# A change to a kernel

A Trainium2 kernel in Tile for eight cores. Each change is traced through the code before it is run; then its result is given, and at the end why.

## The inputs

From the reference program:

~~~python
kernel_name = 'mk_vit_tower_d2_tok_img512_r4_68f498'
~~~

The reference program's inputs, by name, type and shape, before any split over the cores:

~~~text
x: bfloat16 [64, 3, 64, 64]
L0_tok_W: bfloat16 [128, 768]
L0_tok_b: bfloat16 [128]
L0_attn_W_in: bfloat16 [512, 128]
L0_attn_b_in: bfloat16 [512]
L0_attn_W_out: bfloat16 [128, 256]
L0_attn_b_out: bfloat16 [128]
L0_ffn_Wg: bfloat16 [128, 8]
L0_ffn_W1: bfloat16 [8, 128, 128]
L0_ffn_b1: bfloat16 [8, 128]
L0_ffn_W2: bfloat16 [8, 128, 128]
L0_ffn_b2: bfloat16 [8, 128]
L0_ffn_gamma: bfloat16 [8, 128]
L0_ffn_beta: bfloat16 [8, 128]
L1_attn_Wq: bfloat16 [8, 128, 128]
L1_attn_bq: bfloat16 [8, 128]
L1_attn_Wk: bfloat16 [8, 128, 128]
L1_attn_bk: bfloat16 [8, 128]
L1_attn_Wv: bfloat16 [8, 128, 128]
L1_attn_bv: bfloat16 [8, 128]
L1_attn_Wo: bfloat16 [1024, 128]
L1_ffn_gate_w: bfloat16 [8, 128]
L1_ffn_biases: bfloat16 [8]
L1_ffn_w1: bfloat16 [8, 128, 256]
L1_ffn_w3: bfloat16 [8, 128, 256]
L1_ffn_w2: bfloat16 [8, 256, 128]
L1_ffn_sw1: bfloat16 [128, 256]
L1_ffn_sw3: bfloat16 [128, 256]
L1_ffn_sw2: bfloat16 [256, 128]
~~~

## The kernel

This version passes the check below.

~~~python
import math
import concourse.bass as bass
import concourse.tile as tile
from concourse import mybir
BF = mybir.dt.bfloat16
F32 = mybir.dt.float32
ALU = mybir.AluOpType
ACT = mybir.ActivationFunctionType
AX = mybir.AxisListType
PS = bass.MemoryType.PSUM
CORES = ("core_a", "core_b", "hbm")
def input_shard_spec():
    return {
        "x": (CORES, None, None, None),
        "L1_attn_Wq": (CORES, None, None),
        "L1_attn_bq": (CORES, None),
        "L1_attn_Wk": (CORES, None, None),
        "L1_attn_bk": (CORES, None),
        "L1_attn_Wv": (CORES, None, None),
        "L1_attn_bv": (CORES, None),
        "L1_attn_Wo": (CORES, None),
    }
def kernel(tc, ins, outs):
    nc = tc.nc
    ins = {k: v[tuple(slice(None) for _ in v.shape)] for k, v in ins.items()}
    outs = [v[tuple(slice(None) for _ in v.shape)] for v in outs]
    class InOrder:
        def __init__(self, eng):
            self.eng = eng
        def __getattr__(self, name):
            f = getattr(self.eng, name)
            def call(*a, **k):
                r = f(*a, **k)
                return tc.keep_in_program_order(r) if hasattr(r, "ins") else r
            return call
    PE, DVE, SC, GP = InOrder(nc.tensor), InOrder(nc.vector), InOrder(nc.scalar), InOrder(nc.gpsimd)
    from contextlib import ExitStack
    with ExitStack() as es:
        wp = es.enter_context(tc.tile_pool(name="wp", bufs=1))
        sp = es.enter_context(tc.tile_pool(name="sp", bufs=2))
        pres = es.enter_context(tc.tile_pool(name="pres", bufs=1, space=PS))
        ptp = es.enter_context(tc.tile_pool(name="ptp", bufs=2, space=PS))
        pa = es.enter_context(tc.tile_pool(name="pa", bufs=4, space=PS))
        def W(shape, dt, name):
            return wp.tile(shape, dt, name=name)
        MM = lambda out, lhsT, rhs, start=False, stop=False: PE.matmul(
            out, lhsT, rhs, start=start, stop=stop, skip_group_check=True)
        x96 = W([96, 1024], BF, "x96")
        xs = ins["x"].rearrange("b c (i p) w -> (b c i) (p w)", p=16)
        nc.sync.dma_start(x96[:, 0:512], xs[:, 0:512])
        nc.scalar.dma_start(x96[:, 512:1024], xs[:, 512:1024])
        tokW = W([128, 768], BF, "tokW")
        nc.sync.dma_start(tokW[:], ins["L0_tok_W"])
        SC.preload_act_table_set("natural_log_exp_and_others")
        tokb = W([1, 128], BF, "tokb")
        nc.sync.dma_start(tokb[:], ins["L0_tok_b"].unsqueeze(0))
        Win = W([128, 4, 128], BF, "Win")
        nc.sync.dma_start(Win[:], ins["L0_attn_W_in"].rearrange("(c p) d -> p c d", p=128))
        bin_ = W([1, 512], BF, "bin_")
        nc.sync.dma_start(bin_[:], ins["L0_attn_b_in"].unsqueeze(0))
        Wout = W([128, 256], BF, "Wout")
        nc.sync.dma_start(Wout[:], ins["L0_attn_W_out"])
        bout = W([1, 128], BF, "bout")
        nc.sync.dma_start(bout[:], ins["L0_attn_b_out"].unsqueeze(0))
        qkv = {}
        for n in ("Wq", "Wk", "Wv"):
            t = W([128, 128], BF, n)
            nc.sync.dma_start(t[:], ins["L1_attn_" + n][0])
            qkv[n] = t
        Wo = W([128, 128], BF, "Wo")
        nc.sync.dma_start(Wo[:], ins["L1_attn_Wo"])
        Wg = W([128, 8], BF, "Wg")
        nc.sync.dma_start(Wg[:], ins["L0_ffn_Wg"])
        W1 = W([128, 8, 128], BF, "W1")
        nc.sync.dma_start(W1[:], ins["L0_ffn_W1"].rearrange("e d h -> d e h"))
        W2 = W([128, 8, 128], BF, "W2")
        nc.sync.dma_start(W2[:], ins["L0_ffn_W2"].rearrange("e h d -> h e d"))
        def ident(t):
            GP.memset(t[:], 0.0)
            GP.affine_select(out=t[:], in_=t[:], compare_op=ALU.not_equal, fill=1.0, base=0,
                             pattern=[[-1, 128]], channel_multiplier=1)
        idb = W([128, 128], BF, "idb")
        ident(idb)
        idf = W([128, 128], F32, "idf")
        ident(idf)
        zt = W([128, 512], BF, "zt")
        DVE.memset(zt[:], 0.0)
        junk = pres.tile([128, 512], F32, name="junk")
        def warm(n, w=512):
            for _ in range(n):
                MM(junk[:, 0:w], zt[:, 0:128], zt[:, 0:w], start=True, stop=True)
        warm(4)
        warm(1, 256)
        ones = W([1, 256], BF, "ones")
        DVE.memset(ones[:], 1.0)
        nq = W([128, 1], F32, "nq")
        DVE.memset(nq[:], -0.25)
        ga = W([128, 256], F32, "ga")
        DVE.memset(ga[:], 0.0)
        bqv = W([1, 256], BF, "bqv")
        GP.dma_start(bqv[:, 0:128], ins["L1_attn_bq"])
        GP.dma_start(bqv[:, 128:256], ins["L1_attn_bv"])
        oh = W([8, 8, 128], BF, "oh")
        GP.memset(oh[:], 0.0)
        GP.affine_select(out=oh[:], in_=oh[:], compare_op=ALU.not_equal, fill=1.0, base=0,
                         pattern=[[-1, 8], [0, 128]], channel_multiplier=1)
        b1 = W([8, 128], BF, "b1")
        GP.dma_start(b1[:], ins["L0_ffn_b1"])
        b2 = W([1, 8, 128], BF, "b2")
        GP.dma_start(b2[:], ins["L0_ffn_b2"].unsqueeze(0))
        gam = W([8, 128], BF, "gam")
        GP.dma_start(gam[:], ins["L0_ffn_gamma"])
        bet = W([8, 128], BF, "bet")
        GP.dma_start(bet[:], ins["L0_ffn_beta"])
        gw = W([8, 128], BF, "gw")
        GP.dma_start(gw[:], ins["L1_ffn_gate_w"])
        gbias = W([1, 8], BF, "gbias")
        GP.dma_start(gbias[:], ins["L1_ffn_biases"].unsqueeze(0))
        def transp(srcs, pool=ptp, tag="tp"):
            pt = pool.tile([128, len(srcs), 128], BF, name="pt", tag=tag)
            for i, s in enumerate(srcs):
                PE.transpose(pt[:, i, 0:s.shape[0]], s, idb[0:s.shape[0], 0:s.shape[0]])
            return pt
        xr = W([96, 2, 4, 8, 16], BF, "xr")
        xT = W([128, 2, 3, 128], BF, "xT")
        WT = W([128, 6, 128], BF, "WT")
        xv = x96[:].rearrange("p (h y j z) -> p h j y z", h=2, y=8, j=4)
        res = pres.tile([128, 128], F32, name="res")
        px = []
        for hh in range(2):
            DVE.tensor_copy(xr[:, hh], xv[:, hh])
            px.append(pa.tile([128, 4, 96], BF, name="px", tag="a"))
            for j in range(4):
                PE.transpose(px[hh][:, j, :], xr[:, hh, j].rearrange("p y z -> p (y z)"), idb[0:96, 0:96])
        for hh in range(2):
            d = xT[:, hh].rearrange("p c (b i j) -> p c b i j", b=8, i=4)
            SC.copy(d, px[hh][:].rearrange("p j (b c i) -> p c b i j", b=8, c=3))
        pt = [transp([tokW[:, i * 128:(i + 1) * 128] for i in (3 * h, 3 * h + 1, 3 * h + 2)]) for h in range(2)]
        DVE.tensor_copy(WT[:, 0:3], pt[0][:])
        DVE.tensor_copy(WT[:, 3:6], pt[1][:])
        MM(res[:], ones[:, 0:128], tokb[:], start=True)
        for k in range(6):
            MM(res[:], xT[:, k % 2, k // 2, :], WT[:, k, :], stop=(k == 5))
        pwin = transp([Win[:, i, :] for i in range(4)], pa, "a")
        bin2 = W([1, 512], BF, "bin2")
        DVE.tensor_scalar(bin2[:, 0:256], bin_[:, 0:256], 2.0, None, ALU.mult)
        WinT = W([128, 4, 128], BF, "WinT")
        SC.mul(WinT[:, 0:2], pwin[:, 0:2], 2.0)
        pto = transp([Wout[:, i * 128:(i + 1) * 128] for i in range(2)], pa, "a")
        RT = 1e5 ** 0.5
        def rsqrt(out, var, bias=0.0):
            l = sp.tile([128, 1], F32, name="lnv")
            SC.activation(l[:], var, ACT.Ln, scale=1e5, bias=1.0)
            SC.activation(out, l[:], ACT.Exp, scale=-0.5, bias=bias)
        def diags(out, col):
            GP.affine_select(out=out[:], in_=col.unsqueeze(2).broadcast_to([128, 8, 128]), compare_op=ALU.is_equal,
                             fill=0.0, base=0, pattern=[[0, 8], [-1, 128]], channel_multiplier=1)
        def layernorm(n, src, want_lo=True, fill=None, mid=None):
            st = sp.tile([128, 6], F32, name="st" + n)
            DVE.bn_stats(st[:], src)
            if fill:
                fill()
            mv = sp.tile([128, 2], F32, name="mv" + n)
            DVE.bn_aggr(mv[:], st[:])
            rs = sp.tile([128, 1], F32, name="rs" + n)
            xc = sp.tile([128, 128], F32, name="xc" + n)
            rsqrt(rs[:], mv[:, 1:2])
            DVE.tensor_scalar(xc[:], src, mv[:, 0:1], RT, ALU.subtract, ALU.mult)
            xh = sp.tile([128, 128], BF, name="xh" + n)
            DVE.tensor_scalar(xh[:], xc[:], rs[:], None, ALU.mult)
            pt = ptp.tile([128, 128], BF, name="ptx", tag="tp")
            PE.transpose(pt[:], xh[:], idb[:])
            if mid:
                mid()
            if want_lo:
                xl = sp.tile([128, 128], BF, name="xl" + n)
                DVE.scalar_tensor_tensor(xl[:], xc[:], rs[:], xh[:], ALU.mult, ALU.subtract)
            hi = sp.tile([128, 128], BF, name="hi" + n)
            DVE.tensor_copy(hi[:], pt[:])
            lo = None
            if want_lo:
                pt = ptp.tile([128, 128], BF, name="ptl", tag="tp")
                PE.transpose(pt[:], xl[:], idb[:])
                lo = sp.tile([128, 128], BF, name="lo" + n)
                DVE.tensor_copy(lo[:], pt[:])
            return hi, lo
        pg = pa.tile([128, 256], F32, name="pg", tag="a")
        ph = pa.tile([128, 256], F32, name="ph", tag="a")
        for c in (2, 3, 0, 1):
            o = (ph if c < 2 else pg)[:, (c % 2) * 128:(c % 2 + 1) * 128]
            MM(o, (bin2 if c < 2 else bin_)[:, c * 128:(c + 1) * 128], ones[:, 0:128], start=(c % 2 == 0))
        MM(ph[:], ones[:, 0:128], ones[:])
        warm(2)
        def fold_transposes():
            nonlocal pqkv
            SC.copy(WinT[:, 2:4], pwin[:, 2:4])
            SC.preload_act_table_set("exp_and_others")
            pqkv = pa.tile([128, 4, 128], BF, name="pqkv", tag="a")
            for i, n in enumerate(("Wq", "Wk", "Wv")):
                PE.transpose(pqkv[:, i, :], qkv[n][:], idb[:])
            for i in range(2):
                PE.transpose(pqkv[:, 3, 2 * i:2 * i + 1], bqv[:, 128 * i:128 * i + 128], idb[0:1, 0:1])
        pqkv = None
        hi, lo = layernorm("1", res[:], mid=fold_transposes)
        for t in (hi, lo):
            for c in range(4):
                o = (ph if c < 2 else pg)[:, (c % 2) * 128:(c % 2 + 1) * 128]
                MM(o, WinT[:, c, :], t[:], stop=(t is lo))
        MM(res[:], ones[:, 0:128], bout[:])
        qkvT = W([128, 3, 128], BF, "qkvT")
        DVE.tensor_copy(qkvT[:], pqkv[:, 0:3])
        bT = W([128, 2, 1], BF, "bT")
        DVE.tensor_copy(bT[:], pqkv[:, 3, 0:4:2].unsqueeze(2))
        pAM = pa.tile([128, 258], F32, name="pAM", tag="a")
        MM(pAM[:, 0:128], qkvT[:, 0, :], qkvT[:, 1, :], start=True)
        MM(pAM[:, 128:129], qkvT[:, 1, :], bT[:, 0, :], start=True)
        MM(pAM[:, 129:257], qkvT[:, 2, :], Wo[:], start=True)
        MM(pAM[:, 257:258], Wo[:], bT[:, 1, :], start=True, stop=True)
        warm(3)
        pH = [pa.tile([128, 4, 128], F32, name="pH", tag="a") for _ in range(2)]
        for i in range(2):
            MM(pH[i][:], b1[:], oh[:, 4 * i:4 * i + 4, :], start=True)
        th = sp.tile([128, 256], F32, name="th")
        SC.activation(th[:], ph[:], ACT.Tanh, scale=0.25, bias=nq[:])
        tg = sp.tile([128, 256], F32, name="tg")
        SC.activation(tg[:], pg[:], ACT.Tanh, scale=0.5)
        WoutT = W([128, 2, 128], F32, "WoutT")
        SC.mul(WoutT[:], pto[:], 0.25)
        SC.activation(ga[:].rearrange("p (s t) -> p s t", t=16)[:, :, 1:], tg[:].rearrange("p (s t) -> p s t", t=16)[:, :, 1:],
                      ACT.Copy, scale=-0.5, bias=0.5)
        mineA = W([128, 258], BF, "mineA")
        SC.mul(mineA[:, 0:129], pAM[:, 0:129], 128.0 ** -0.5)
        SC.copy(mineA[:, 129:258], pAM[:, 129:258])
        w1 = W([128, 9, 256], BF, "w1")
        GP.tensor_copy(w1[:, 7:9, 0:1], mineA[:, 256:258].unsqueeze(2))
        nc.sync.dma_start(w1[:, 8, :], ins["L1_ffn_sw1"])
        nc.sync.dma_start(w1[:, 0:8, :], ins["L1_ffn_w1"].rearrange("e d h -> d e h"))
        w3 = W([128, 9, 256], BF, "w3")
        GP.tensor_copy(w3[:, 7:9, 0:1], mineA[:, 256:258].unsqueeze(2))
        nc.sync.dma_start(w3[:, 8, :], ins["L1_ffn_sw3"])
        nc.sync.dma_start(w3[:, 0:8, :], ins["L1_ffn_w3"].rearrange("e d h -> d e h"))
        w2 = W([128, 9, 2, 128], BF, "w2")
        nc.sync.dma_start(w2[:, 8], ins["L1_ffn_sw2"].rearrange("(h c) d -> h c d", c=2))
        nc.sync.dma_start(w2[:, 0:8], ins["L1_ffn_w2"].rearrange("e (h c) d -> h e c d", c=2))
        SC.preload_act_table_set("natural_log_exp_and_others")
        u = sp.tile([128, 256], F32, name="u")
        gb = sp.tile([128, 256], F32, name="gb")
        H = [sp.tile([128, 128], F32, name="H%d" % c) for c in range(2)]
        sl = [slice(0, 128), slice(128, 256)]
        for c in range(2):
            DVE.scalar_tensor_tensor(u[:, sl[c]], th[:, sl[c]], 1.0, ph[:, sl[c]], ALU.add, ALU.max)
        for c in range(2):
            DVE.scalar_tensor_tensor(gb[:, sl[c]], tg[:, sl[c]], 1.0, u[:, sl[c]], ALU.add, ALU.mult)
        for c in range(2):
            DVE.tensor_tensor_scan(H[c][:], ga[:, sl[c]], gb[:, sl[c]], 0.0, ALU.mult, ALU.add)
            MM(res[:], H[c][:], WoutT[:, c, :], stop=(c == 1))
        bmask = W([128, 8, 16], BF, "bmask")
        GP.memset(bmask[:], 1.0)
        GP.affine_select(out=bmask[:], in_=bmask[:], compare_op=ALU.is_ge, fill=0.0, base=0,
                         pattern=[[-16, 8], [0, 16]], channel_multiplier=1)
        GP.affine_select(out=bmask[:], in_=bmask[:], compare_op=ALU.is_ge, fill=0.0, base=15,
                         pattern=[[16, 8], [0, 16]], channel_multiplier=-1)
        allA = W([128, 8, 258], BF, "allA")
        with tc.collective(replica_groups=[list(range(8))], shared_outs=[allA[:]], sems=1) as cc:
            (recv,) = cc.sems
            cc.remote_dma_broadcast_einops(allA[:], mineA[:], remote_sem=recv, repeat="R p f -> S p R f")
            cc.wait_inc(recv, 16, acquire=[allA[:]])
        YS = (0, 4, 6, 8)
        yof = lambda t, e: t[0][:, e] if e < 4 else t[1][:, e - 4] if e < 6 else t[2][:, e - 6]
        pY = [pa.tile([128, b - a, 128], F32, name="pY", tag="a") for a, b in zip(YS[:2], YS[1:])]
        for i in range(2):
            MM(pY[i][:], ones[:, 0:128], b2[:, YS[i]:YS[i + 1], :], start=True)
        warm(3)
        hi, lo = layernorm("2", res[:])
        pl = ptp.tile([128, 8], F32, name="pl", tag="tp")
        for e in range(8):
            MM(pH[e // 4][:, e % 4, :], W1[:, e, :], hi[:], stop=True)
            if e == 1:
                MM(pl[:], hi[:], Wg[:], start=True)
            if e == 3:
                MM(pl[:], lo[:], Wg[:], stop=True)
        warm(1)
        hT = [W([128, 4, 128], BF, "hT%d" % i) for i in range(2)]
        for i in range(2):
            SC.activation(hT[i][:], pH[i][:], ACT.Relu)
        lg = sp.tile([128, 8], F32, name="lg")
        DVE.tensor_copy(lg[:], pl[:])
        mx = sp.tile([128, 8], F32, name="mx")
        DVE.max(mx[:], lg[:])
        o = [sp.tile([128, 8], BF, name="o%d" % k) for k in range(2)]
        for k in range(2):
            DVE.tensor_tensor(o[k][:], lg[:], mx[:, k:k + 1].broadcast_to([128, 8]), ALU.is_equal)
        o1f = sp.tile([128, 8], F32, name="o1f")
        DVE.tensor_tensor(o1f[:], lg[:], mx[:, 1:2].broadcast_to([128, 8]), ALU.is_equal)
        dm = sp.tile([128, 1], F32, name="dm")
        DVE.tensor_sub(dm[:], mx[:, 1:2], mx[:, 0:1])
        od = [W([128, 8, 128], BF, "od%d" % k) for k in range(2)]
        diags(od[0], o[0][:])
        def od1(e):
            DVE.tensor_scalar(od[1][:, e, :], idb[:], o1f[:, e:e + 1], None, ALU.mult)
        GP.affine_select(out=od[1][:, 4:8], in_=o[1][:, 4:8].unsqueeze(2).broadcast_to([128, 4, 128]),
                         compare_op=ALU.is_equal, fill=0.0, base=0, pattern=[[0, 4], [-1, 128]], channel_multiplier=1)
        for e in range(4):
            od1(e)
        pY.append(pa.tile([128, 2, 128], F32, name="pY", tag="a"))
        for e in range(8):
            MM(yof(pY, e), hT[e // 4][:, e % 4], W2[:, e, :], stop=True)
            if e == 3:
                MM(pY[2][:], ones[:, 0:128], b2[:, 6:8, :], start=True)
        pn = ptp.tile([8, 2, 128], BF, name="pn", tag="tp")
        for k in range(2):
            PE.transpose(pn[:, k, :], o[k][:], idb[:])
        ed = sp.tile([128, 1], F32, name="ed")
        SC.activation(ed[:], dm[:], ACT.Exp)
        YE = [W([128, b - a, 128], BF, "YE%d" % a) for a, b in zip(YS, YS[1:])]
        SC.copy(YE[0][:], pY[0][:])
        ls = sp.tile([128, 1], F32, name="ls")
        SC.activation(ls[:], ed[:], ACT.Ln, bias=1.0)
        SC.copy(YE[1][:], pY[1][:])
        DVE.tensor_copy(YE[2][:], pY[2][:])
        oT = sp.tile([8, 2, 128], BF, name="oT")
        SC.copy(oT[:], pn[:])
        lng = sp.tile([128, 2], F32, name="lng")
        LR = 0.5 * math.log(1e5)
        DVE.tensor_scalar(lng[:, 0:1], ls[:], -1.0, LR, ALU.mult, ALU.add)
        DVE.tensor_scalar(lng[:, 1:2], dm[:], ls[:], LR, ALU.subtract, ALU.add)
        kbm = W([128, 8], BF, "kbm")
        DVE.tensor_copy(kbm[:], allA[:, :, 128])
        g = sp.tile([128, 2], F32, name="g")
        SC.activation(g[:], lng[:], ACT.Exp)
        c0 = sp.tile([128, 8], F32, name="c0")
        DVE.tensor_scalar(c0[:], o[0][:], g[:, 0:1], None, ALU.mult)
        py = [pa.tile([128, 128], F32, name="py", tag="a") for _ in range(2)]
        for e in range(8):
            MM(py[0][:], od[0][:, e, :], yof(YE, e), start=(e == 0), stop=(e == 7))
            if e == 3:
                warm(1, 256)
        pGB = ptp.tile([128, 2, 128], F32, name="pGB", tag="tp")
        for k in range(2):
            MM(pGB[:, k, :], oT[:, k, :], gam[:], start=(k == 0), stop=(k == 1))
        GB = sp.tile([128, 2, 128], F32, name="GB")
        SC.copy(GB[:], pGB[:])
        for e in range(8):
            MM(py[1][:], od[1][:, e, :], yof(YE, e), start=(e == 0), stop=(e == 7))
        oTc = sp.tile([8, 128], BF, name="oTc")
        w = [sp.tile([128, 128], F32, name="w2k") for _ in range(2)]
        mv = [sp.tile([128, 2], F32, name="mv2k") for _ in range(2)]
        a2 = [sp.tile([128, 1], F32, name="a2k") for _ in range(2)]
        st = [sp.tile([128, 6], F32, name="st2k") for _ in range(2)]
        hA = sp.tile([128, 128], F32, name="hA")
        h2 = sp.tile([128, 128], F32, name="h2")
        def slot_w(k):
            DVE.scalar_tensor_tensor(w[k][:], py[k][:], mv[k][:, 0:1], GB[:, k, :], ALU.subtract, ALU.mult)
        DVE.bn_stats(st[0][:], py[0][:])
        oc = sp.tile([128, 8], BF, name="oc")
        DVE.scalar_tensor_tensor(oc[:], o[1][:], g[:, 1:2], c0[:], ALU.mult, ALU.add)
        DVE.bn_aggr(mv[0][:], st[0][:])
        rsqrt(a2[0][:], mv[0][:, 1:2], lng[:, 0:1])
        pc = ptp.tile([8, 128], BF, name="pc", tag="tp")
        PE.transpose(pc[:], oc[:], idb[:])
        SC.mul(oTc[:], pc[:], 1.0 / RT)
        pk = ptp.tile([8, 128], BF, name="pk", tag="tp")
        PE.transpose(pk[:], kbm[:], idb[:])
        kbr = W([8, 128], BF, "kbr")
        MM(res[:], oTc[:], bet[:])
        pgw = ptp.tile([128, 8], BF, name="pgw", tag="tp")
        PE.transpose(pgw[:], gw[:], idb[0:8, 0:8])
        warm(3)
        DVE.bn_stats(st[1][:], py[1][:])
        slot_w(0)
        DVE.bn_aggr(mv[1][:], st[1][:])
        rsqrt(a2[1][:], mv[1][:, 1:2], lng[:, 1:2])
        slot_w(1)
        DVE.scalar_tensor_tensor(hA[:], w[0][:], a2[0][:], res[:], ALU.mult, ALU.add)
        mbs = sp.tile([128, 1], F32, name="mbs")
        DVE.reduce_sum(mbs[:], allA[:, :, 257], AX.X)
        DVE.scalar_tensor_tensor(h2[:], w[1][:], a2[1][:], hA[:], ALU.mult, ALU.add)
        SC.copy(kbr[:], pk[:])
        gwT = W([128, 8], BF, "gwT")
        SC.copy(gwT[:], pgw[:])
        pG = [pa.tile([128, 2, 128], F32, name="pG", tag="a") for _ in range(4)]
        for i in range(4):
            MM(pG[i][:], kbr[:], oh[:, 2 * i:2 * i + 2, :], start=True)
        warm(2)
        mbd = sp.tile([128, 128], BF, name="mbd")
        def vbias():
            DVE.tensor_copy(mbd[:], mbs[:].broadcast_to([128, 128]))
        MM(res[:], idf[:], h2[:], start=True)
        hi, _ = layernorm("3", h2[:], want_lo=False, fill=vbias)
        MM(res[:], mbd[:], idb[:])
        GT = W([128, 8, 8, 16], BF, "GT")
        for i in range(8):
            MM(pG[i // 2][:, i % 2, :], allA[:, i, 0:128], hi[:], stop=True)
        warm(2)
        for i in range(4):
            d = GT[:, :, i * 2:(i + 1) * 2, :].rearrange("p b h q -> p h b q")
            (DVE.tensor_copy if i % 2 == 0 else SC.copy)(d, pG[i][:].rearrange("p h (b q) -> p h b q", b=8))
        Vm = W([128, 8, 128], BF, "Vm")
        pS = ptp.tile([128, 8, 16], F32, name="pS", tag="tp")
        for b in range(8):
            MM(pS[:, b, :], GT[:, b].rearrange("p h q -> p (h q)"), hi[:, b * 16:(b + 1) * 16], start=True, stop=True)
        pV = [pa.tile([128, 4, 128], F32, name="pV", tag="a") for _ in range(2)]
        for hf in range(2):
            MM(pV[hf][:], hi[:], allA[:, hf * 4:(hf + 1) * 4, 129:257], start=True, stop=True)
        warm(4)
        m8 = sp.tile([128, 8], F32, name="m8")
        Sm = sp.tile([128, 8, 16], F32, name="Sm")
        Ex = sp.tile([128, 8, 16], F32, name="Ex")
        s8 = sp.tile([128, 8], F32, name="s8")
        r8 = sp.tile([128, 8], F32, name="r8")
        P = sp.tile([128, 8, 16], BF, name="P")
        halves = [slice(0, 4), slice(4, 8)]
        wide = lambda t, z: t[:, z].unsqueeze(2).broadcast_to([128, 4, 16])
        for z in halves:
            DVE.reduce_max(m8[:, z], pS[:, z], AX.X)
        for z in halves:
            DVE.tensor_sub(Sm[:, z], pS[:, z], wide(m8, z))
            SC.activation(Ex[:, z], Sm[:, z], ACT.Exp)
        for hf in range(2):
            SC.copy(Vm[:, hf * 4:(hf + 1) * 4, :], pV[hf][:])
        for z in halves:
            DVE.reduce_sum(s8[:, z], Ex[:, z], AX.X)
        for z in halves:
            DVE.reciprocal(r8[:, z], s8[:, z])
        for z in halves:
            DVE.tensor_mul(P[:, z], Ex[:, z], wide(r8, z))
        pT = ptp.tile([128, 8, 16], BF, name="pT", tag="tp")
        PE.transpose(pT[:].rearrange("p h q -> p (h q)"), P[:].rearrange("p b k -> p (b k)"), idb[:])
        HS = (0, 5, 8)
        PT = [W([128, b - a, 8, 16], BF, "PT%d" % a) for a, b in zip(HS, HS[1:])]
        for t, a, b in zip(PT, HS, HS[1:]):
            DVE.tensor_mul(t[:], pT[:, a:b, :].unsqueeze(2).broadcast_to([128, b - a, 8, 16]),
                           bmask[:].unsqueeze(1).broadcast_to([128, b - a, 8, 16]))
        for t, a, b in zip(PT, HS, HS[1:]):
            for h in range(a, b):
                MM(res[:], t[:, h - a].rearrange("p b q -> p (b q)"), Vm[:, h, :], stop=(h == 7))
        pl = ptp.tile([128, 16], F32, name="pl4", tag="tp")
        MM(pl[:, 0:8], zt[0:1, 0:128], gbias[:], start=True)
        MM(pl[:, 8:16], ones[:, 0:128], gbias[:])
        warm(5)
        hi, lo = layernorm("4", res[:])
        SC.preload_act_table_set("silu_and_others")
        dg = W([128, 8, 128], BF, "dg")
        EX = [[8], [0], [1, 2], [3, 4], [5, 6], [7]]
        U, V, S, HH, PY, Y = {}, {}, {}, {}, {}, {}
        def up_u(q):
            t = pa.tile([128, 2, 2, 128], F32, name="pu", tag="a")
            U[q] = t[:, 0:len(EX[q])]
            V[q] = t[:, 1:2]
            up(w1, U[q], q)
        def up_v(q):
            if len(EX[q]) == 2:
                V[q] = pa.tile([128, 2, 2, 128], F32, name="pv", tag="a")[:]
            up(w3, V[q], q)
        def up(wt, po, q):
            for i, e in enumerate(EX[q]):
                for c in range(2):
                    MM(po[:, i, c, :], wt[:, e, c:256:2], hi[:], start=True, stop=True)
        def silu(q):
            S[q] = W([128, 2, 2, 128], BF, "su%d" % q)
            SC.activation(S[q][:, 0:len(EX[q])], U[q], ACT.Silu)
        def gate(q):
            n = len(EX[q])
            HH[q] = W([128, 2, 2, 128], BF, "hh%d" % q)
            DVE.tensor_mul(HH[q][:, 0:n], S[q][:, 0:n], V[q])
        def down(q):
            if q:
                PY[q] = (junk[:, 0:128].rearrange("p (i d) -> p i d", i=1) if q == 5 else
                         pa.tile([128, 2, 128], F32, name="pyq", tag="a")[:] if q == 4 else
                         ptp.tile([128, 2, 128], F32, name="pyq", tag="tp")[:])
            for i, e in enumerate(EX[q]):
                for c in range(2):
                    if q == 0:
                        MM(res[:], HH[q][:, i, c, :], w2[:, e, c, :], stop=(c == 1))
                    else:
                        MM(PY[q][:, i, :], HH[q][:, i, c, :], w2[:, e, c, :], start=(c == 0), stop=(c == 1))
        def out(q):
            for i, e in enumerate(EX[q]):
                MM(res[:], dg[:, e, :], Y[q][:, i, :])
        def evac(q, f):
            n = len(EX[q])
            Y[q] = W([128, 2, 128], BF, "Y%d" % q)
            f(Y[q][:, 0:n], PY[q][:, 0:n, :])
        def tiny(n, w=1, dt=F32):
            return sp.tile([128, w], dt, name=n)
        up_u(1)
        up_v(1)
        silu(1)
        MM(pl[:, 0:8], hi[:], gwT[:])
        MM(pl[:, 8:16], hi[:], gwT[:])
        up_u(2)
        silu(2)
        MM(pl[:, 0:8], lo[:], gwT[:])
        MM(pl[:, 8:16], lo[:], gwT[:])
        up_v(2)
        up_u(3)
        lg = tiny("lg4", 16)
        DVE.tensor_copy(lg[:], pl[:])
        gate(1)
        mx = tiny("mx4", 8)
        DVE.max(mx[:], lg[:, 0:8])
        mb = tiny("mb4", 8)
        DVE.max(mb[:], lg[:, 8:16])
        o4 = sp.tile([128, 2, 8], F32, name="o4")
        DVE.tensor_tensor(o4[:], lg[:, 8:16].unsqueeze(1).broadcast_to([128, 2, 8]),
                          mb[:, 0:2].unsqueeze(2).broadcast_to([128, 2, 8]), ALU.is_equal)
        t2 = tiny("t2", 2)
        SC.activation(t2[:], mx[:, 0:2], ACT.Tanh, scale=0.5)
        silu(3)
        up_v(3)
        up_u(4)
        silu(4)
        gate(2)
        tp = tiny("tp2", 2)
        GP.tensor_scalar(tp[:], t2[:], 1.0, 1e-20, ALU.add, ALU.max)
        sm = tiny("sm")
        GP.tensor_tensor(sm[:], tp[:, 0:1], tp[:, 1:2], ALU.add)
        ct = sp.tile([128, 2, 8], F32, name="ct")
        GP.tensor_tensor(ct[:], o4[:], tp[:].unsqueeze(2).broadcast_to([128, 2, 8]), ALU.mult)
        cu = tiny("cu", 8)
        GP.tensor_tensor(cu[:], ct[:, 0, :], ct[:, 1, :], ALU.add)
        cw = tiny("cw", 8, BF)
        rc = tiny("rc")
        DVE.reciprocal(rc[:], sm[:])
        GP.tensor_scalar(cw[:], cu[:], rc[:], None, ALU.mult)
        diags(dg, cw[:])
        gate(3)
        up_v(4)
        down(1)
        evac(1, SC.copy)
        up_u(5)
        up_v(5)
        silu(5)
        down(2)
        gate(4)
        up_u(0)
        up_v(0)
        silu(0)
        evac(2, SC.copy)
        down(3)
        evac(3, SC.copy)
        gate(5)
        gate(0)
        down(4)
        evac(4, SC.copy)
        down(5)
        evac(5, DVE.tensor_copy)
        out(1)
        out(2)
        out(3)
        down(0)
        out(4)
        out(5)
        fin = W([128, 128], BF, "fin")
        SC.copy(fin[:], res[:])
        every = [W([128, 512], BF, "every%d" % z) for z in range(2)]
        with tc.collective(replica_groups=[list(range(8))], shared_outs=[t[:] for t in every], sems=2) as cc:
            for z in range(2):
                cc.remote_dma_broadcast_einops(every[z][:], fin[64 * z:64 * z + 64, :], remote_sem=cc.sems[z],
                                               repeat="R (q s) f -> S (R q) (s f)", sizes={"s": 4})
            for z in range(2):
                cc.wait_inc(cc.sems[z], 16, acquire=[every[z][:]])
        od = outs[0].rearrange("b n d -> (b n) d").rearrange("(r h q s) d -> h r q (s d)", r=8, h=2, s=4)
        for z, eng in enumerate((nc.sync, nc.scalar)):
            eng.dma_start(od[z], every[z][:])
~~~

## The check

Each version is built for the chip and then run in the instruction-level simulator with its race detector on. The run must end, and the outputs must be finite and agree with the reference within bounds. A version can fail by a data race, a semaphore race, a deadlock, NaN or inf, wrong values, a read of memory that it has not written, or a refusal by the build. The simulator fills memory that was never written with NaN and refuses most reads of bytes that still belong to an earlier tile. Tile gives a tile its slot at its first write; tiles of one tag take their slots in the order in which the code first writes them, while other ready work may be reordered; a deadlock over slots is found when the kernel is built. The race detector takes semaphore waits and drains, with what follows from them, as order. Queue order serves between TensorE's matmuls and transposes, except in the row-tile case below; on another engine it does not order a compute instruction's write after an earlier compute instruction's read, whatever the distance. It also counts as data races, when nothing orders them, two engines on one PSUM bank and 32-partition quadrant, reads included; two matmuls from different row tiles of one tiling mode into one bank and quadrant; and two Pool instructions in which different Q7 cores both read or both write the same 16 partitions, the cores being counted from each operand's start partition. A wait on an engine's compute instruction covers its earlier compute instructions. Most reads of SBUF or PSUM bytes last written under another tensor's name are refused, padding included.

## Change 1, to the kernel above

~~~diff
--- before.py
+++ after.py
@@ -2,6 +2,8 @@
 import concourse.bass as bass
 import concourse.tile as tile
 from concourse import mybir
+from concourse import replica_groups as RG
+from concourse.libnrt import PhysicalAddress
 BF = mybir.dt.bfloat16
 F32 = mybir.dt.float32
 ALU = mybir.AluOpType
@@ -553,13 +555,18 @@
         out(5)
         fin = W([128, 128], BF, "fin")
         SC.copy(fin[:], res[:])
-        every = [W([128, 512], BF, "every%d" % z) for z in range(2)]
-        with tc.collective(replica_groups=[list(range(8))], shared_outs=[t[:] for t in every], sems=2) as cc:
-            for z in range(2):
-                cc.remote_dma_broadcast_einops(every[z][:], fin[64 * z:64 * z + 64, :], remote_sem=cc.sems[z],
-                                               repeat="R (q s) f -> S (R q) (s f)", sizes={"s": 4})
-            for z in range(2):
-                cc.wait_inc(cc.sems[z], 16, acquire=[every[z][:]])
-        od = outs[0].rearrange("b n d -> (b n) d").rearrange("(r h q s) d -> h r q (s d)", r=8, h=2, s=4)
-        for z, eng in enumerate((nc.sync, nc.scalar)):
-            eng.dma_start(od[z], every[z][:])
+        gath = nc.dram_tensor("gath", [1024, 128], BF)
+        with tc.collective(replica_groups=[list(range(8))], shared_outs=[gath[:, :]], sems=1) as cc:
+            for arm in tc.SwitchCoreId([mybir.EngineType.Pool], n=128):
+                rank = arm.logical % 8
+                node = arm.logical - rank
+                to = RG.logical_to_physical_core_id(node, arm.node_id_4)
+                pa0 = PhysicalAddress.from_phys(to, node_id=arm.node_id_4)
+                cc.remote_dma(gath[128 * rank:128 * rank + 128, :], fin[:], remote_sem=cc.sems[0],
+                              pid=pa0.pnc, routing_id=pa0.rid,
+                              dma_engine_mask=RG.get_dma_mask_from_physical(int(arm) % 128, to))
+                if rank == 0:
+                    inc = sum(bin(RG.get_dma_mask_from_physical(RG.logical_to_physical_core_id(node + r, arm.node_id_4), to)).count("1")
+                              for r in range(8))
+                    cc.wait_inc(cc.sems[0], inc, acquire=[gath[:, :]])
+        nc.sync.dma_start(outs[0].rearrange("b n d -> (b n) d"), gath[:, :])
~~~

### Trace

1. Hunks in order.
   - Imports: `RG` and `PhysicalAddress` are added. No buffer is touched.
   - Tail: the two SBUF tiles `every0` and `every1` (128 x 512 bf16, 1 KiB per partition each) disappear, as do their two broadcasts, two semaphores, two `wait_inc(..., 16, ...)` calls and the two output DMAs on `nc.sync` and `nc.scalar`.
   - New: a DRAM tensor `gath` [1024, 128] bf16, one collective with `sems=1`, a switch over 128 core ids on the Pool engine, one `remote_dma` per arm, a `wait_inc` only under `if rank == 0`, and one `nc.sync.dma_start` from `gath` to `outs[0]`.
   - No PSUM bank, pool tag or index of the earlier code changes.

2. Shapes. `fin` is `W([128, 128], BF, "fin")`. The destination `gath[128 * rank:128 * rank + 128, :]` is 128 rows of 128.
   - For rank 0 it is rows 0..127, for rank 3 rows 384..511, for rank 7 rows 896..1023. Eight disjoint blocks cover 1024 rows.
   - Each row is 256 bytes, so a block is 32 KiB and `gath` is 256 KiB of DRAM.
   - In the old view, `"(r h q s) d -> h r q (s d)"` with r=8, h=2, q=16, s=4 puts core r's tokens at rows 128r..128r+127. The new flat copy puts row 128r+p at the same place, so row order agrees.

3. Dtypes and engines. The old code wrote bf16 `every` tiles to `outs[0]` from sync and scalar queues, so there was no cast on those queues. The new copy reads bf16 `gath` on `nc.sync` and also needs no cast. DRAM to DRAM is an ordinary DMA, and no PSUM operand reaches Pool: `fin` is in SBUF. Nothing illegal is visible here. The builder's handling of a plain DRAM tensor in `shared_outs`, and of `SwitchCoreId`, is not printed.

4. Who receives? Run the arms.
   - Arm logical 0: `rank = 0`, `node = 0`, `to` is the physical core of logical 0. It sends rows 0..127 to that core.
   - Arm logical 3: `rank = 3`, `node = 3 - 3 = 0`, `to` is again the physical core of logical 0. Rows 384..511 go to logical 0's `gath`.
   - Arm logical 7: `rank = 7`, `node = 0`, same `to`. Rows 896..1023 go there.
   - Arm logical 11 would give rank 3 and node 8, but the group is `list(range(8))`.

   So `to` does not depend on `rank`. Every core issues one transfer and all eight land at logical core 0. `remote_dma` names one `pid` and one `routing_id`; it is not the broadcast that was removed.

5. Does the wait count match? `inc` sums the set bits of the mask from each of the eight source cores to `to`, and each sender uses `dma_engine_mask=RG.get_dma_mask_from_physical(int(arm) % 128, to)`. The sum uses `RG.logical_to_physical_core_id(node + r, arm.node_id_4)` for the source, where the sender uses `int(arm) % 128`. These agree if the arm's integer value is the physical id, which its use with a function named "from_physical" suggests; the definition is not shown. On that reading each transfer adds one per engine in its mask, and the wait requires the whole total. The Trainium skill says that only a full count proves that data has landed, since an intermediate value does not tell which bytes have; here the target is the full sum, so no partial set of senders meets it. No semaphore race is seen.

6. Is the read on core 0 ordered? `cc.wait_inc(cc.sems[0], inc, acquire=[gath[:, :]])` sits in the Pool arm for rank 0, and `nc.sync.dma_start(..., gath[:, :])` follows the collective in the trace. The acquire names the entire tensor read by the sync DMA, so Tile has a dependence to carry from Pool to SP. Core 0 therefore copies complete rows, and its eight source blocks do not overlap.

7. What happens on cores 1..7? Their arm skips the `if rank == 0` body, so they wait for nothing. That alone cannot hang them: the transfers' increments go to core 0's semaphore. The final line, however, lies outside both the switch and any rank test: `nc.sync.dma_start(outs[0].rearrange("b n d -> (b n) d"), gath[:, :])`. Every core runs it on its own `gath`.

8. Could some other line write `gath` on core 1? The tensor is made by `nc.dram_tensor("gath", [1024, 128], BF)` with no external kind. The only write to it is the `remote_dma`, and by step 4 its destination is core 0 for every rank, core 1's own block included. There is no memset and no load into `gath`. Could the name denote one DRAM buffer for all eight cores? The code addresses a specific core with `pid=pa0.pnc, routing_id=pa0.rid`, which makes sense for per-core copies. Even if it were shared, cores 1..7 would read it without a wait. Hence 1024 x 128 never-written elements are copied on seven cores.

9. Effect of that copy. Never-written memory holds NaN in the simulator, and the DMA reads it on cores 1..7. Before the change, the broadcast gave every core both `every` tiles, each core waited for 16 on both semaphores, and each wrote the complete output. There is no output sharding spec in the file that would excuse seven cores from producing the result. Whether the comparison looks at all eight outputs or only the first is not printed; that is the one way out.

10. Removed waits. The two old waits guarded only `every[z]`, which no longer exists. Nothing earlier relied on them: `allA` has its own `recv` wait. `fin` has no later writer, so a sender's outstanding transfer cannot read replaced bytes.

11. Weighing. Core 0's path closes through the full-count wait in step 6. The certain fault is that seven cores copy an unfilled `gath`. It arises on every schedule, and shows as NaN rather than as finite errors; it could also be reported as the unwritten read itself. Less likely are a builder refusal over the DRAM shared output or the switch, and a pass if only core 0's output is compared. Forecast: NaN in an output.

Verdict before the run: it produces NaN or inf (chance of passing: 32 in 100).

### Result

The version produced NaN or inf.

~~~text
concourse.bass_interp.WorkerFailure: Worker process crashed during simulation: 4 (exit code 1)
Worker 4 raised bass_rust.NonfiniteError: gath has 131072 nan elements, 100%
~~~

## Why change 1 failed

Another version passed the same check. Against the failing version:

~~~diff
--- before.py
+++ after.py
@@ -557,7 +557,7 @@
         SC.copy(fin[:], res[:])
         gath = nc.dram_tensor("gath", [1024, 128], BF)
         with tc.collective(replica_groups=[list(range(8))], shared_outs=[gath[:, :]], sems=1) as cc:
-            for arm in tc.SwitchCoreId([mybir.EngineType.Pool], n=128):
+            for arm in tc.SwitchCoreId([mybir.EngineType.Pool, mybir.EngineType.SP], n=128):
                 rank = arm.logical % 8
                 node = arm.logical - rank
                 to = RG.logical_to_physical_core_id(node, arm.node_id_4)
@@ -569,4 +569,4 @@
                     inc = sum(bin(RG.get_dma_mask_from_physical(RG.logical_to_physical_core_id(node + r, arm.node_id_4), to)).count("1")
                               for r in range(8))
                     cc.wait_inc(cc.sems[0], inc, acquire=[gath[:, :]])
-        nc.sync.dma_start(outs[0].rearrange("b n d -> (b n) d"), gath[:, :])
+                    nc.sync.dma_start(outs[0].rearrange("b n d -> (b n) d"), gath[:, :])
~~~

Every arm computes `node = arm.logical - rank` and sends to `to`, the physical core of `node`: for the group `list(range(8))`, all eight 128-row blocks land in logical core 0's `gath`. On the other seven cores nothing ever writes `gath`. Yet `nc.sync.dma_start(outs[0].rearrange("b n d -> (b n) d"), gath[:, :])` stands outside the switch and runs on every core. Only rank 0's arm announces a count; for the other arms the join pads it, so their copy proceeds with no data arrived. Worker 4 reads 1024 x 128 = 131072 never-written elements, the 100% of NaN in the message. The message names `gath`, the source.

The rule comes from the check's text and the message: unwritten memory is NaN, and a plain DMA that reads it as bfloat16 ends the run.

The repair moves the copy into `if rank == 0` and adds `mybir.EngineType.SP` to the switch, which lets the SP copy sit in the arm. The seven bad reads vanish, so the fault is cured. That version passes with only core 0 writing the result, so the other cores' outputs are not needed.

On a chip the seven cores would copy stale DRAM into their own unused outputs, and core 0's result would stand: only the checker objects.

The trace in hindsight. The forecast was right. Steps 4 and 8 decided it: `to` is core 0 for every rank, so seven `gath` buffers stay empty. False steps:
- 6, "a dependence to carry from Pool to SP": `wait_inc` executes nothing; the later reader of `gath` waits.
- 7, "they wait for nothing", and 8, "without a wait": the copy after the join waits for the largest count, padded on those cores.
- 9, "that is the one way out": the repair passes with one core writing, yet this version failed, at `gath` itself.

Step 5 assumed `int(arm)` is physical and one increment per mask bit; the passing version, with the same `inc`, supports the total. Step 3's doubt over a DRAM shared output and `SwitchCoreId` is settled: the build accepts both.

To carry over. When a broadcast to all cores becomes a gather to one, check that every later read of the gathered buffer is confined to the receiving core, since code outside the core switch still runs on the others.
